# A change to a kernel

A Trainium2 kernel in Tile for eight cores. Each change is traced through the code before it is run; then its result is given, and at the end why.

## The reference

~~~python
import numpy as np
import jax
import jax.numpy as jnp
def _softmax(x, axis=-1):
    return jax.nn.softmax(x, axis=axis)
def _gelu(x):
    return jax.nn.gelu(x, approximate=True)
def _silu(x):
    return jax.nn.silu(x)
def _sigmoid(x):
    return jax.nn.sigmoid(x)
def _layernorm(x, axis=-1, eps=1e-05):
    m = jnp.mean(x, axis=axis, keepdims=True)
    v = jnp.var(x, axis=axis, keepdims=True)
    return (x - m) / jnp.sqrt(v + eps)
def _scatter_add(tgt, idx, src, axis=0):
    return tgt.at[idx].add(src)
def _segment_sum(src, seg, n):
    return jax.ops.segment_sum(src, seg, n)
kernel_name = 'mk_adj_resnorm_d2_adj_r2_a623fd'
def setup_float32(seed: int=0):
    np.random.seed(seed)
    _w = jnp.asarray
    def _rec_inputs():
        import jax
        import jax.numpy as jnp
        _gk = jax.random.key(0)
        x = -0.000929 + 1 * jax.random.normal(jax.random.fold_in(_gk, 1), (8192, 64), jnp.float32)
        _a = jax.random.bernoulli(jax.random.fold_in(_gk, 2), 0.000488281, (8192, 8192))
        _a = jnp.logical_or(_a, jnp.swapaxes(_a, -1, -2))
        _a = jnp.logical_or(_a, jnp.eye(8192, dtype=bool))
        _af = _a.astype(jnp.float32)
        adj = _af
        return (x, adj)
    x, adj = _rec_inputs()
    def _L0_gnn_setup():
        import jax, jax.numpy as jnp
        import numpy as np
        N, D_IN, D_OUT = (8192, 64, 64)
        AVG_DEG = 32.0
        L2_EPS = 1e-12
        key = jax.random.key(0)
        kx, ka, kw, kb = jax.random.split(key, 4)
        X = jax.random.normal(kx, (N, D_IN), dtype=jnp.float32)
        adj = (jax.random.uniform(ka, (N, N)) < AVG_DEG / N).astype(jnp.float32)
        bound = 1.0 / np.sqrt(2 * D_IN)
        W = jax.random.uniform(kw, (2 * D_IN, D_OUT), dtype=jnp.float32, minval=-bound, maxval=bound)
        b = jax.random.uniform(kb, (D_OUT,), dtype=jnp.float32, minval=-bound, maxval=bound)
        return {'X': X, 'adj': adj, 'W': W, 'b': b}
    _L0_gnn_all = _L0_gnn_setup()
    _L0_gnn_in = {k: v for k, v in _L0_gnn_all.items() if k in ('W', 'b')}
    del _L0_gnn_all
    def _L1_gnn_setup():
        import jax, jax.numpy as jnp
        import numpy as np
        N = 8192
        F = 64
        O = 64
        key = jax.random.key(0)
        k1, k2, k3 = jax.random.split(key, 3)
        features = jax.random.normal(k1, (N, F), dtype=jnp.float32)
        adj = jax.random.uniform(k2, (N, N), dtype=jnp.float32)
        W = jax.random.normal(k3, (O, 2 * F), dtype=jnp.float32)
        return {'features': features, 'adj': adj, 'W': W}
    _L1_gnn_all = _L1_gnn_setup()
    _L1_gnn_in = {k: v for k, v in _L1_gnn_all.items() if k in ('W',)}
    del _L1_gnn_all
    return {'x': x, 'adj': adj, 'L0_gnn_W': _L0_gnn_in['W'], 'L0_gnn_b': _L0_gnn_in['b'], 'L1_gnn_W': _L1_gnn_in['W']}
def reference_float32(x, adj, L0_gnn_W, L0_gnn_b, L1_gnn_W):
    import jax
    import jax.numpy as jnp
    def _L0_gnn_ref(X, adj, W, b):
        import jax, jax.numpy as jnp
        import numpy as np
        N, D_IN, D_OUT = (8192, 64, 64)
        AVG_DEG = 32.0
        L2_EPS = 1e-12
        deg = jnp.clip(jnp.sum(adj, axis=1, keepdims=True) + 1.0, 1.0, None)
        h_neigh = (adj @ X + X) / deg
        concat = jnp.concatenate([X, h_neigh], axis=1)
        z = concat @ W + b
        out = jax.nn.relu(z)
        norm = jnp.linalg.norm(out, axis=1, keepdims=True)
        return out / jnp.maximum(norm, L2_EPS)
    def _L1_gnn_ref(features, adj, W):
        import jax, jax.numpy as jnp
        import numpy as np
        N = 8192
        F = 64
        O = 64
        deg = jnp.sum(adj, axis=1, keepdims=True)
        neigh = adj @ features / (deg + 1.0)
        data = jnp.concatenate([features, neigh], axis=-1)
        return data @ W.T
    x = _layernorm(x + _L0_gnn_ref(x, adj, L0_gnn_W, L0_gnn_b), axis=-1)
    x = _layernorm(x + _L1_gnn_ref(x, adj, L1_gnn_W), axis=-1)
    return x
_drawn_inputs = setup_float32
def setup_float32(seed=0):
    import zlib
    import numpy as np
    out = dict(_drawn_inputs(seed))
    spreads = {}
    factors = {'L0_gnn_b': 2.874}
    for name, (base, spread) in spreads.items():
        noise = np.random.default_rng([zlib.crc32(name.encode()), seed]).standard_normal(out[name].shape)
        drawn = base * np.exp(spread * noise) if base else spread * noise
        out[name] = jnp.asarray(drawn.astype(out[name].dtype))
    for name, factor in factors.items():
        out[name] = (out[name] * factor).astype(out[name].dtype)
    return out
def setup_inputs():
    return {k: jnp.asarray(v).astype(jnp.bfloat16) for k, v in setup_float32(0).items()}
def reference(**inputs):
    out = reference_float32(**{k: v.astype(jnp.float32) for k, v in inputs.items()})
    return jax.tree.map(lambda v: v.astype(jnp.bfloat16), out)
~~~

## The kernel

This version passes the check below.

~~~python
from concourse import mybir, masks
import concourse.bass as bass
from concourse.libnrt import PhysicalAddress, get_dma_mask_from_physical, logical_to_physical_core_id
def input_shard_spec():
    return {"adj": (("core_a", "core_b", "hbm"), None), "x": (("core_a", "core_b", "hbm"), None)}
def kernel(tc, ins, outs):
    nc = tc.nc
    bf, f32 = mybir.dt.bfloat16, mybir.dt.float32
    OP = mybir.AluOpType
    AF = mybir.ActivationFunctionType
    x, adj, W0, b0, W1 = (ins[k] for k in ("x", "adj", "L0_gnn_W", "L0_gnn_b", "L1_gnn_W"))
    out = outs[0]
    GROUPS = [list(range(8))]
    NB = 32
    adj_v = adj[:, :].rearrange("(g i rb) (a c) -> rb g a i c", g=4, i=32, rb=8, a=4)
    x_v = x[:, :].rearrange("(p r) f -> p (r f)", p=128)
    out_v = out[:, :].rearrange("(c p r) f -> p c (r f)", c=8, p=128)
    ENG = {mybir.EngineType.DVE, mybir.EngineType.PE, mybir.EngineType.Activation, mybir.EngineType.Pool, mybir.EngineType.SP}
    with (
        tc.tile_pool(name="const", bufs=1) as cp,
        tc.tile_pool(name="ld", bufs=4) as lp,
        tc.tile_pool(name="adjT", bufs=1) as ap_,
        tc.tile_pool(name="work", bufs=3) as wp,
        tc.tile_pool(name="pset", bufs=1, space=bass.MemoryType.PSUM) as pset,
        tc.tile_pool(name="pacc", bufs=2, space=bass.MemoryType.PSUM) as pacc,
        tc.tile_pool(name="pm", bufs=2, space=bass.MemoryType.PSUM) as pm,
    ):
        xo = cp.tile([128, 8, 64], bf, name="xo")
        w0s = cp.tile([64, 2, 64], bf, name="w0s")
        w1r = cp.tile([64, 128], bf, name="w1r")
        bias = cp.tile([128, 64], bf, name="bias")
        nc.sync.dma_start(out=xo[:].rearrange("p t f -> p (t f)"), in_=x_v)
        nc.scalar.dma_start(out=w0s[:], in_=W0[:, :].rearrange("(t k) n -> k t n", t=2))
        eps = cp.tile([128, 1], f32, name="eps")
        warm = cp.tile([128, 1], f32, name="warm")
        nc.vector.memset(eps[:], 1e-5)
        nc.scalar.activation(out=warm[:], in_=eps[:], func=AF.Sqrt)
        yall = [cp.tile([128, 8, 64], bf, name=f"ya{k}") for k in range(8)]
        xw = cp.tile([128, 8, 8, 65], bf, name="xw")
        og = [cp.tile([128, 8, 256], bf, name=f"og{h}") for h in range(2)]
        xwo = cp.tile([128, 8, 65], bf, name="xwo")
        z0 = cp.tile([128, 8, 64], f32, name="z0")
        d2 = cp.tile([128, 8], f32, name="d2")
        e2 = cp.tile([128, 8], f32, name="e2")
        identb = cp.tile([128, 128], bf, name="identb")
        identf = cp.tile([128, 128], f32, name="identf")
        zero = cp.tile([128, 128], bf, name="zero")
        w1c = cp.tile([64, 2, 64], f32, name="w1c")
        ob = [cp.tile([128, 4, 64], bf, name=f"ob{h}") for h in range(2)]
        ms_cm = tc.manual_schedule(engines=ENG)
        ms_cm.__enter__()
        masks.make_identity(nc, identb[:])
        masks.make_identity(nc, identf[:])
        cc_cm = tc.collective(replica_groups=GROUPS, shared_outs=[y[:] for y in yall] + [xw[:], og[0][:], og[1][:]], sems=11)
        cc = cc_cm.__enter__()
        nc.gpsimd.memset(xwo[:, :, 64:65], 1.0)
        nc.vector.memset(zero[:], 0.0)
        xto_p = pset.tile([64, 8, 128], bf, name="xto_p", tag="s0")
        xto = cp.tile([64, 8, 128], bf, name="xto")
        for k in range(8):
            nc.tensor.transpose(out=xto_p[:, k, :], in_=xo[:, k, :], identity=identb[:])
        nc.scalar.copy(out=xto[:, 0:4, :], in_=xto_p[:, 0:4, :])
        nc.vector.tensor_copy(out=xto[:, 4:8, :], in_=xto_p[:, 4:8, :])
        zo_p = [pset.tile([128, 8, 64], f32, name=f"zo_p{t}", tag=f"s{1 + t}") for t in range(2)]
        for t in range(2):
            for k in range(8):
                nc.tensor.matmul(out=zo_p[t][:, k, :], lhsT=xto[:, k, :], rhs=w0s[:, 1 - t, :], start=True, stop=True)
        nc.scalar.copy(out=xwo[:, 0:4, 0:64], in_=zo_p[0][:, 0:4, :])
        nc.vector.tensor_copy(out=xwo[:, 4:8, 0:64], in_=zo_p[0][:, 4:8, :])
        inc = cc.remote_dma_broadcast_einops(
            xw[:].rearrange("p e k f -> p (e k f)"), xwo[:].rearrange("p k f -> p (k f)"), remote_sem=cc.sems[8],
            repeat="R (m e) f -> S (R m) (e f)", sizes={"e": 8},
        )
        cc.wait_inc(cc.sems[8], inc, acquire=[xw[:]])
        nc.scalar.dma_start(out=bias[:], in_=b0[None, :].to_broadcast([128, 64]))
        nc.scalar.dma_start(out=w1r[:], in_=W1[:, :])
        def setup2():
            nc.vector.tensor_tensor(
                out=z0[:], in0=zo_p[1][:], in1=bias[:].unsqueeze(1).to_broadcast([128, 8, 64]), op=OP.add
            )
            wcen = cp.tile([64, 2, 64], f32, name="wcen")
            st, mv = cp.tile([64, 2, 6], f32, name="wst"), cp.tile([64, 2, 2], f32, name="wmv")
            w1p = pm.tile([64, 2, 64], f32, name="w1p", tag="m")
            nc.vector.tensor_copy(out=wcen[:, 0, :], in_=w1r[:, 64:128])
            nc.vector.tensor_tensor(out=wcen[:, 1, :], in0=w1r[:, 0:64], in1=identf[0:64, 0:64], op=OP.add)
            for t in range(2):
                nc.vector.bn_stats(out=st[:, t, :], in_=wcen[:, t, :])
            for t in range(2):
                nc.vector.bn_aggr(out=mv[:, t, :], in_=st[:, t, :])
            for t in range(2):
                nc.vector.tensor_scalar(out=wcen[:, t, :], in0=wcen[:, t, :], scalar1=mv[:, t, 0:1], scalar2=None, op0=OP.subtract)
            for t in range(2):
                nc.tensor.transpose(out=w1p[:, t, :], in_=wcen[:, t, :], identity=identf[0:64, 0:64])
            nc.scalar.copy(out=w1c[:], in_=w1p[:])
            for j in range(4):
                acc2.append(pset.tile([128, 512], f32, name=f"acc2{j}", tag=f"s{j}"))
                nc.tensor.matmul(out=acc2[j][:, 0:128], lhsT=zero[:], rhs=zero[:], start=True, stop=False, skip_group_check=True)
        acc2 = []
        def a2(rb):
            return acc2[rb // 2][:, 64 * (rb % 2):64 * (rb % 2) + 64]
        adjT = [ap_.tile([128, NB, 128], f32, name=f"aT{k}") for k in range(8)]
        aTb = [
            t[:].rearrange("p t i -> p (t i)").bitcast(bf).rearrange("p (t i two) -> p t i two", t=NB, two=2) for t in adjT
        ]
        st8 = [dict() for _ in range(8)]
        def wt(rb, name, shape, dt=f32):
            st8[rb][name] = wp.tile(shape, dt, name=name)
            return st8[rb][name]
        def load_t(rb, g):
            A = lp.tile([128, 1024], f32, name="A")
            nc.sync.dma_start(out=A[:].bitcast(bf), in_=adj_v[rb, g])
            st8[rb][g] = A
        def tr(rb, g, lo=0, hi=NB):
            nc.vector.transpose(
                out=adjT[rb][:, lo:hi, 32 * g:32 * g + 32],
                in_=st8[rb][g][:].rearrange("p (q b) -> p b q", b=NB)[:, lo:hi, :],
            )
        def l1(rb, lo=0, hi=64):
            if lo == 0:
                st8[rb]["acc"] = pacc.tile([128, 65], f32, name="acc")
                nc.tensor.matmul(out=st8[rb]["acc"][:], lhsT=identb[:], rhs=xwo[:, rb, :], start=True, stop=False)
            acc = st8[rb]["acc"]
            for r in range(lo, hi):
                nc.tensor.matmul(
                    out=acc[:], lhsT=aTb[rb][:, r // 2, :, r % 2], rhs=xw[:, r // 8, r % 8, :], start=False, stop=(r == 63)
                )
        def ln_a(rb, fast):
            acc = st8[rb]["acc"]
            d1, z, zr = wt(rb, "d1", [128, 1]), wt(rb, "z", [128, 64]), wt(rb, "zr", [128, 64])
            sq, ss, rn = wt(rb, "sq", [128, 64]), wt(rb, "ss", [128, 1]), wt(rb, "rn", [128, 1])
            nc.vector.tensor_scalar(out=d1[:], in0=acc[:, 64:65], scalar1=1.0, scalar2=None, op0=OP.max)
            nc.vector.scalar_tensor_tensor(out=z[:], in0=z0[:, rb, :], scalar=d1[:], in1=acc[:, 0:64], op0=OP.mult, op1=OP.add)
            nc.scalar.activation(out=zr[:], in_=z[:], func=AF.Relu)
            if fast:
                nc.vector.scalar_tensor_tensor(out=sq[:], in0=z[:], scalar=0.0, in1=z[:], op0=OP.max, op1=OP.mult, accum_out=ss[:])
            else:
                nc.scalar.activation(out=sq[:], in_=zr[:], func=AF.Square, accum_out=ss[:])
            nc.scalar.activation(out=rn[:], in_=ss[:], func=AF.Sqrt)
            nc.scalar.copy(out=d2[:, rb:rb + 1], in_=acc[:, 64:65])
            nc.gpsimd.tensor_scalar(out=e2[:, rb:rb + 1], in0=d2[:, rb:rb + 1], scalar1=d2[:, rb:rb + 1], scalar2=1e-5, op0=OP.mult, op1=OP.mult)
        def ln_b(rb):
            u, n, e1 = wt(rb, "u", [128, 64]), wt(rb, "n", [128, 1]), wt(rb, "e1", [128, 1])
            s = st8[rb]
            nc.vector.scalar_tensor_tensor(out=n[:], in0=s["d1"][:], scalar=1e-12, in1=s["rn"][:], op0=OP.mult, op1=OP.max)
            nc.vector.tensor_scalar(out=e1[:], in0=n[:], scalar1=n[:], scalar2=1e-5, op0=OP.mult, op1=OP.mult)
            nc.vector.scalar_tensor_tensor(out=u[:], in0=xo[:, rb, :], scalar=n[:], in1=s["zr"][:], op0=OP.mult, op1=OP.add)
        def ln_c(rb):
            s = st8[rb]
            st, rs = wt(rb, "st", [128, 6]), wt(rb, "rs", [128, 1])
            nc.vector.bn_stats(out=st[:], in_=s["u"][:].unsqueeze(2).to_broadcast([128, 64, 2]))
            nc.scalar.activation(out=rs[:], in_=st[:, 2:3], func=AF.Sqrt, scale=1.0 / 64, bias=s["e1"][:])
        def ln_d(rb):
            nc.vector.reciprocal(out=st8[rb]["rs"][:], in_=st8[rb]["rs"][:])
        def pe_t(rb):
            ut_p = pm.tile([64, 128], f32, name="ut_p", tag="m")
            nc.tensor.transpose(out=ut_p[:], in_=st8[rb]["u"][:], identity=identf[:])
            ut = wt(rb, "ut", [64, 128])
            nc.scalar.copy(out=ut[:], in_=ut_p[:])
        def pe_y(rb):
            y_p = pm.tile([128, 64], f32, name="y_p", tag="m")
            nc.tensor.matmul(out=y_p[:], lhsT=st8[rb]["ut"][:], rhs=w1c[:, 0, :], start=True, stop=True)
            ymine = wt(rb, "ymine", [128, 64], bf)
            nc.scalar.activation(out=ymine[:], in_=y_p[:], func=AF.Copy, scale=st8[rb]["rs"][:])
            ya = yall[rb]
            inc = cc.remote_dma_broadcast_einops(
                ya[:].rearrange("p e f -> p (e f)"), ymine[:], remote_sem=cc.sems[rb],
                repeat="R (m e) f -> S (R m) (e f)", sizes={"e": 8},
            )
            cc.wait_inc(cc.sems[rb], inc, acquire=[ya[:]])
        def pe_s0(rb):
            rd = wt(rb, "rd", [128, 1])
            nc.gpsimd.tensor_scalar(out=rd[:], in0=st8[rb]["rs"][:], scalar1=d2[:, rb:rb + 1], scalar2=None, op0=OP.mult)
        def pe_s1(rb):
            s_p = pm.tile([128, 64], f32, name="s_p", tag="m")
            nc.tensor.matmul(out=s_p[:], lhsT=st8[rb]["ut"][:], rhs=w1c[:, 1, :], start=True, stop=True)
            own = wt(rb, "own", [128, 64], bf)
            nc.scalar.activation(out=own[:], in_=s_p[:], func=AF.Copy, scale=st8[rb]["rd"][:])
        def pe_s2(rb):
            nc.tensor.matmul(out=a2(rb), lhsT=identb[:], rhs=st8[rb]["own"][:], start=False, stop=False, skip_group_check=True)
        def l2(k, rb):
            for e in range(8):
                r = 8 * e + k
                nc.tensor.matmul(
                    out=a2(rb), lhsT=aTb[rb][:, r // 2, :, r % 2], rhs=yall[k][:, e, :],
                    start=False, stop=(k == 7 and e == 7), skip_group_check=True,
                )
        for rb in range(8):
            for g in range(4):
                load_t(rb, g)
        pid = nc.sync.partition_id()
        def run(kq):
            for k, q in kq:
                l2(k, q)
        done = set()
        for t in range(8):
            p, pp = t - 1, t - 2
            early, was_early = p >= 3, pp >= 3
            todo = [(k, q) for k in range(pp + 1 if t >= 4 else pp) for q in range(p + 1) if (k, q) not in done]
            if t == 7:
                todo, rest = todo[:9], todo[9:] + [(k, 7) for k in range(6)]
            done.update(todo)
            if t == 1:
                setup2()
            if was_early:
                ln_d(pp)
            tr(t, 0)
            if was_early:
                pe_t(pp)
            if p >= 0:
                l1(p, 0, 20)
            if pp >= 0:
                if not was_early:
                    pe_t(pp)
                    ln_d(pp)
            if p >= 0 and not was_early:
                l1(p, 20, 40)
            if pp >= 0:
                pe_y(pp)
                pe_s0(pp)
            if p >= 0:
                l1(p, 20 if was_early else 40, 64)
            tr(t, 1)
            if pp >= 0:
                pe_s1(pp)
                run(todo[:2])
                pe_s2(pp)
            run(todo[2:])
            if p >= 0 and early:
                ln_a(p, p == 6)
            tr(t, 2)
            if p >= 0:
                if early:
                    ln_b(p)
                else:
                    ln_a(p, False)
            if t < 7:
                if early:
                    ln_c(p)
                tr(t, 3)
                if p >= 0 and not early:
                    ln_b(p)
                    ln_c(p)
        for c in range(4):
            tr(7, 3, 8 * c, 8 * c + 8)
            if c == 0:
                ln_c(6)
                pe_t(6)
            l1(7, 16 * c, 16 * c + 16)
        ln_d(6)
        pe_y(6)
        ln_a(7, True)
        run(rest[:5])
        ln_b(7)
        pe_s0(6)
        pe_t(7)
        ln_c(7)
        ln_d(7)
        run(rest[5:7])
        pe_y(7)
        pe_s0(7)
        pe_s1(6)
        first = rest[7:] + [(6, q) for q in range(8)]
        last = [kq for kq in first if kq[1] >= 4]
        first = [kq for kq in first if kq[1] < 4]
        run(first[:2])
        pe_s2(6)
        run(first[2:])
        pe_s1(7)
        n_early = 6
        run(last[:n_early])
        pe_s2(7)
        run([(7, q) for q in range(4)])
        run(last[n_early:])
        run([(7, q) for q in range(4, 8)])
        n2 = [dict() for _ in range(4)]
        def stat(j):
            s = n2[j]
            s["st"] = cp.tile([128, 2, 3], f32, name=f"st2{j}")
            s["rs"] = cp.tile([128, 2], f32, name=f"rs2{j}")
            s["nb"] = cp.tile([128, 2], f32, name=f"nb2{j}")
            nc.vector.bn_stats(
                out=s["st"][:].rearrange("p h c -> p (h c)"), in_=acc2[j][:, 0:128].rearrange("p (h f) -> p f h", h=2)
            )
            for h in range(2):
                nc.scalar.activation(
                    out=s["rs"][:, h:h + 1], in_=s["st"][:, h, 2:3], func=AF.Sqrt, scale=1.0 / 64,
                    bias=e2[:, 2 * j + h:2 * j + h + 1],
                )
        def norm(j):
            s = n2[j]
            nc.vector.reciprocal(out=s["rs"][:], in_=s["rs"][:])
            if j < 3:
                nc.vector.scalar_tensor_tensor(
                    out=s["nb"][:], in0=s["st"][:, :, 1], scalar=-1.0, in1=s["rs"][:], op0=OP.mult, op1=OP.mult
                )
            for h in range(2):
                o = ob[j // 2][:, 2 * (j % 2) + h, :]
                if h == 0 or j == 3:
                    nc.vector.tensor_scalar(
                        out=o, in0=a2(2 * j + h), scalar1=s["st"][:, h, 1:2], scalar2=s["rs"][:, h:h + 1],
                        op0=OP.subtract, op1=OP.mult,
                    )
                else:
                    nc.scalar.activation(
                        out=o, in_=a2(2 * j + h), func=AF.Identity, scale=s["rs"][:, h:h + 1], bias=s["nb"][:, h:h + 1]
                    )
        def send(h):
            for arm in tc.SwitchCoreId([mybir.EngineType.Pool], n=128):
                rank = arm.logical % 8
                dst = logical_to_physical_core_id(arm.logical - rank)
                to = PhysicalAddress.from_phys(dst)
                mask = get_dma_mask_from_physical(int(arm) % 128, dst)
                cc.remote_dma(
                    og[h][:, rank, :], ob[h][:].rearrange("p a f -> p (a f)"), remote_sem=cc.sems[9 + h],
                    pid=to.pnc, routing_id=to.rid, dma_engine_mask=mask,
                )
                if rank == 0:
                    total = sum(
                        bin(get_dma_mask_from_physical(logical_to_physical_core_id(arm.logical + r), dst)).count("1")
                        for r in range(8)
                    )
                    cc.wait_inc(cc.sems[9 + h], total, acquire=[og[h][:]])
        stat(0)
        stat(1)
        norm(0)
        stat(2)
        norm(1)
        send(0)
        stat(3)
        norm(2)
        norm(3)
        send(1)
        cc_cm.__exit__(None, None, None)
        ms_cm.__exit__(None, None, None)
        with tc.If(pid == 0):
            for h in range(2):
                nc.sync.dma_start(out=out_v[:, :, 256 * h:256 * h + 256], in_=og[h][:])
~~~

## The check

Each version is built for the chip and then run in the instruction-level simulator with its race detector on. The run must end, and the outputs must be finite and agree with the reference within bounds. A version can fail by a data race, a semaphore race, a deadlock, NaN or inf, wrong values, a read of memory that it has not written, or a refusal by the build. The simulator fills memory that was never written with NaN and refuses most reads of bytes that still belong to an earlier tile. Tile gives a tile its slot at its first write; tiles of one tag take their slots in the order in which the code first writes them, while other ready work may be reordered; a deadlock over slots is found when the kernel is built.

## Change 1, to the kernel above

~~~diff
--- before.py
+++ after.py
@@ -12,9 +12,9 @@
     out = outs[0]
     GROUPS = [list(range(8))]
     NB = 32
-    adj_v = adj[:, :].rearrange("(g i rb) (a c) -> rb g a i c", g=4, i=32, rb=8, a=4)
-    x_v = x[:, :].rearrange("(p r) f -> p (r f)", p=128)
-    out_v = out[:, :].rearrange("(c p r) f -> p c (r f)", c=8, p=128)
+    adj_v = adj[:, :].rearrange("(hr gp g i l) (a s h c) -> hr l h gp a i g s c", hr=2, gp=2, g=2, i=32, l=4, a=4, s=2, h=2)
+    x_v = x[:, :].rearrange("(h p l) f -> p h (l f)", h=2, p=128)
+    out_v = out[:, :].rearrange("(c h p l) f -> h p c (l f)", c=8, h=2, p=128)
     ENG = {mybir.EngineType.DVE, mybir.EngineType.PE, mybir.EngineType.Activation, mybir.EngineType.Pool, mybir.EngineType.SP}
     with (
         tc.tile_pool(name="const", bufs=1) as cp,
@@ -29,7 +29,7 @@
         w0s = cp.tile([64, 2, 64], bf, name="w0s")
         w1r = cp.tile([64, 128], bf, name="w1r")
         bias = cp.tile([128, 64], bf, name="bias")
-        nc.sync.dma_start(out=xo[:].rearrange("p t f -> p (t f)"), in_=x_v)
+        nc.sync.dma_start(out=xo[:].rearrange("p (h l) f -> p h (l f)", h=2), in_=x_v)
         nc.scalar.dma_start(out=w0s[:], in_=W0[:, :].rearrange("(t k) n -> k t n", t=2))
         eps = cp.tile([128, 1], f32, name="eps")
         warm = cp.tile([128, 1], f32, name="warm")
@@ -106,24 +106,30 @@
         def wt(rb, name, shape, dt=f32):
             st8[rb][name] = wp.tile(shape, dt, name=name)
             return st8[rb][name]
-        def load_t(rb, g):
-            A = lp.tile([128, 1024], f32, name="A")
-            nc.sync.dma_start(out=A[:].bitcast(bf), in_=adj_v[rb, g])
-            st8[rb][g] = A
-        def tr(rb, g, lo=0, hi=NB):
+        def load_t(rb, j):
+            A = lp.tile([128, 2, 2, 256], f32, name="A")
+            for g in range(2):
+                for c in range(2):
+                    nc.sync.dma_start(out=A[:, g, c].bitcast(bf), in_=adj_v[rb // 4, rb % 4, j // 2, j % 2][:, :, g, c])
+            st8[rb][j] = A
+        def tr(rb, j, lo=0, hi=16):
+            h, gp = divmod(j, 2)
             nc.vector.transpose(
-                out=adjT[rb][:, lo:hi, 32 * g:32 * g + 32],
-                in_=st8[rb][g][:].rearrange("p (q b) -> p b q", b=NB)[:, lo:hi, :],
+                out=adjT[rb][:, 16 * h + lo:16 * h + hi, 64 * gp:64 * gp + 64].rearrange("p t (g i) -> p t g i", g=2),
+                in_=st8[rb][j][:].rearrange("p g s (m t) -> p t g (s m)", t=16)[:, lo:hi],
             )
-        def l1(rb, lo=0, hi=64):
-            if lo == 0:
+        def cols(rb, k, e):
+            return aTb[rb][:, 16 * (k // 4) + 2 * e + k % 4 // 2, :, k % 2]
+        def l1(rb, h, lo=0, hi=8):
+            if (h, lo) == (0, 0):
                 st8[rb]["acc"] = pacc.tile([128, 65], f32, name="acc")
                 nc.tensor.matmul(out=st8[rb]["acc"][:], lhsT=identb[:], rhs=xwo[:, rb, :], start=True, stop=False)
             acc = st8[rb]["acc"]
-            for r in range(lo, hi):
-                nc.tensor.matmul(
-                    out=acc[:], lhsT=aTb[rb][:, r // 2, :, r % 2], rhs=xw[:, r // 8, r % 8, :], start=False, stop=(r == 63)
-                )
+            for e in range(lo, hi):
+                for k in range(4 * h, 4 * h + 4):
+                    nc.tensor.matmul(
+                        out=acc[:], lhsT=cols(rb, k, e), rhs=xw[:, e, k, :], start=False, stop=(k == 7 and e == 7)
+                    )
         def ln_a(rb, fast):
             acc = st8[rb]["acc"]
             d1, z, zr = wt(rb, "d1", [128, 1]), wt(rb, "z", [128, 64]), wt(rb, "zr", [128, 64])
@@ -179,9 +185,8 @@
             nc.tensor.matmul(out=a2(rb), lhsT=identb[:], rhs=st8[rb]["own"][:], start=False, stop=False, skip_group_check=True)
         def l2(k, rb):
             for e in range(8):
-                r = 8 * e + k
                 nc.tensor.matmul(
-                    out=a2(rb), lhsT=aTb[rb][:, r // 2, :, r % 2], rhs=yall[k][:, e, :],
+                    out=a2(rb), lhsT=cols(rb, k, e), rhs=yall[k][:, e, :],
                     start=False, stop=(k == 7 and e == 7), skip_group_check=True,
                 )
         for rb in range(8):
@@ -192,86 +197,64 @@
             for k, q in kq:
                 l2(k, q)
         done = set()
+        def todo(t, hf, ky):
+            r = [
+                (k, q) for k in range(ky) for q in range(t + 1)
+                if (k, q) not in done and (q < t or k < 4 * hf)
+            ]
+            return r
+        def pairs(r):
+            done.update(r)
+            run(r)
         for t in range(8):
             p, pp = t - 1, t - 2
-            early, was_early = p >= 3, pp >= 3
-            todo = [(k, q) for k in range(pp + 1 if t >= 4 else pp) for q in range(p + 1) if (k, q) not in done]
-            if t == 7:
-                todo, rest = todo[:9], todo[9:] + [(k, 7) for k in range(6)]
-            done.update(todo)
-            if t == 1:
+            if p >= 0:
+                l1(p, 1)
+            tr(t, 0)
+            if p >= 0:
+                ln_a(p, p >= 4)
+            if pp >= 0:
+                r = todo(p, 2, pp)
+                pairs(r[:max(2, len(r) // 2)])
+            tr(t, 1)
+            if t == 0:
                 setup2()
-            if was_early:
-                ln_d(pp)
-            tr(t, 0)
-            if was_early:
-                pe_t(pp)
-            if p >= 0:
-                l1(p, 0, 20)
+            if p >= 0:
+                ln_b(p)
+                ln_c(p)
+                pe_t(p)
+            l1(t, 0)
+            if p >= 0:
+                pe_y(p)
+            tr(t, 2)
+            if p >= 0:
+                ln_d(p)
+                pe_s0(p)
+                pe_s1(p)
             if pp >= 0:
-                if not was_early:
-                    pe_t(pp)
-                    ln_d(pp)
-            if p >= 0 and not was_early:
-                l1(p, 20, 40)
-            if pp >= 0:
-                pe_y(pp)
-                pe_s0(pp)
-            if p >= 0:
-                l1(p, 20 if was_early else 40, 64)
-            tr(t, 1)
-            if pp >= 0:
-                pe_s1(pp)
-                run(todo[:2])
-                pe_s2(pp)
-            run(todo[2:])
-            if p >= 0 and early:
-                ln_a(p, p == 6)
-            tr(t, 2)
-            if p >= 0:
-                if early:
-                    ln_b(p)
-                else:
-                    ln_a(p, False)
+                pairs(todo(p, 2, pp + 1))
+            if p >= 0:
+                pe_s2(p)
             if t < 7:
-                if early:
-                    ln_c(p)
                 tr(t, 3)
-                if p >= 0 and not early:
-                    ln_b(p)
-                    ln_c(p)
-        for c in range(4):
+        for c in range(2):
             tr(7, 3, 8 * c, 8 * c + 8)
-            if c == 0:
-                ln_c(6)
-                pe_t(6)
-            l1(7, 16 * c, 16 * c + 16)
-        ln_d(6)
-        pe_y(6)
+            l1(7, 1, 4 * c, 4 * c + 4)
         ln_a(7, True)
-        run(rest[:5])
+        r = todo(7, 2, 6)
+        pairs(r)
         ln_b(7)
-        pe_s0(6)
-        pe_t(7)
         ln_c(7)
         ln_d(7)
-        run(rest[5:7])
+        pe_s0(7)
+        r = todo(7, 2, 7)
+        pairs(r[:2])
+        pe_t(7)
         pe_y(7)
-        pe_s0(7)
-        pe_s1(6)
-        first = rest[7:] + [(6, q) for q in range(8)]
-        last = [kq for kq in first if kq[1] >= 4]
-        first = [kq for kq in first if kq[1] < 4]
-        run(first[:2])
-        pe_s2(6)
-        run(first[2:])
         pe_s1(7)
-        n_early = 6
-        run(last[:n_early])
+        pairs(r[2:])
         pe_s2(7)
-        run([(7, q) for q in range(4)])
-        run(last[n_early:])
-        run([(7, q) for q in range(4, 8)])
+        run([(7, q) for q in range(8)])
         n2 = [dict() for _ in range(4)]
         def stat(j):
             s = n2[j]
@@ -334,4 +317,4 @@
         ms_cm.__exit__(None, None, None)
         with tc.If(pid == 0):
             for h in range(2):
-                nc.sync.dma_start(out=out_v[:, :, 256 * h:256 * h + 256], in_=og[h][:])
+                nc.sync.dma_start(out=out_v[h], in_=og[h][:])
~~~

### Trace

1. Hunks in order.
- `adj_v`, `x_v`, `out_v`: a core's 1024 rows become (h p l); adj columns become (a s h c).
- `xo` load: split over h.
- `load_t`/`tr`: tile `A` is [128,2,2,256] f32, filled by four DMAs; the transpose has three free dims.
- `cols`, `l1`, `l2`: new index into `aTb`; `l1` runs in halves over `pacc` tag `acc`.
- Main loop: new order of `setup2`, `l1`, `ln_*`, `pe_*` and pairs. Touches tags `m`, `acc`, `s0`..`s3`, the `wp` tags, sems 0..7.
- Tail and output DMA: reordered; `out_v[h]`.

2. Do the x rows match the received layout? The local row is 512h+4p+l, held at `xo[p, 4h+l]`. The broadcast `"R (m e) f -> S (R m) (e f)"` puts p=8m+e on partition 16R+m. So `xw[16R+m, e, 4h+l]` is node 1024R+512h+32m+4e+l.

3. Do the adj columns match? The column is 2048a+1024s+512h+c with c in 0..511. `adj_v[rb // 4, rb % 4, j // 2, j % 2]` has dims a i g s c, and `[:, :, g, c]` leaves [4,32,512]. The destination `A[:, g, c].bitcast(bf)` is [128,512], 1 KiB per partition. Four of them fill all 4 KiB of `A`, so nothing unwritten is read. Each AP stays inside its tensor.

4. Transpose: `"p g s (m t) -> p t g (s m)"`, t=16. s steps 256 and m steps 16 with count 16, so (s m) merges to step 16, count 32. The input is [128,16,2,32] with steps 1, 512, 16. The output slice is [128,16,2,32] with steps 128, 32, 1. A 32x32 block moves partition 32a+i, free 16s+m to partition 32a+16s+m = 16R+m (R=2a+s), free i. The row position is 64gp+32g+i = p. Is a third free dim legal? The Trainium skill's SBUF page describes an operand as one start address plus step/count pairs in a 4-D layout, with dim 0 giving the partitions; this operand keeps dim 0 plain and is written with three later dims. A limit particular to this instruction is not stated, so a small risk remains.

5. `cols`: f32 index 16m+t holds columns 32m+2t+two. Since 2t+two = 4e+l, t = 2e+l//2 and two = l%2. The code gives `16 * (k // 4) + 2 * e + k % 4 // 2` and `k % 2`. For k=5, e=3: 16+6+0=22, two=1; node offset 512+12+1, matching. `xw[:, e, k, :]` and `yall[k][:, e, :]` agree.

6. Are halves ready when read? `l1(t, 0)` reads t indices 0..15, written by `tr(t,0)` and `tr(t,1)` above it. `l1(p, 1)` at the next trip reads 16..31, written by `tr(p,2)` and `tr(p,3)`. Tail: c=0 writes 16..23 of gp=1 and `l1(7,1,0,4)` reads up to 16+6+1=23; c=1 gives 24..31. Only `(h, lo) == (0, 0)` starts a group, and stop falls on k=7, e=7, the last matmul. The group closes correctly.

7. `acc` slots, two: acc[t] is first written at `l1(t,0)` and takes acc[t-2]'s slot, whose readers are in `ln_a(t-2)` at trip t-1, earlier on DVE and ACT. No cycle. PSUM banks remain 4+2+2=8.

8. `setup2` now runs at t=0. `acc2[0..2]` take the slots of `xto_p`, `zo_p0`, `zo_p1`; the last reader of `zo_p1` is the `z0` add at the head of `setup2`. `z0` exists before `ln_a(0)` at t=1, and `w1c` before `pe_y(0)`. Each acc2 bank is cleared before its first l2 or `pe_s2`.

9. Pair coverage. Trip t=1: p=0, pp=-1, no pairs; `pe_s2(0)` adds onto zeros. Trip t=4: first k<2, q<=3, then k<=2, q<=3; every y(k) named was sent by trip 3. Trip t=7 ends with k<=5, q<=6 done. Tail: `todo(7,2,6)` gives (0..5,7), `todo(7,2,7)` gives (6,0..7), then (7,0..7). Total 42+6+8+8=64, no pair twice. All `pe_s2` calls precede the k=7 stop. This closes.

10. The normalisation chain. `ln_c` writes `rs` as `func=AF.Sqrt, scale=1.0 / 64, bias=s["e1"][:]`, a standard deviation. `ln_d` replaces it in place: `nc.vector.reciprocal(out=st8[rb]["rs"][:], in_=st8[rb]["rs"][:])`. `pe_y` multiplies by it: `scale=st8[rb]["rs"][:]`. Which comes first? The old loop had `ln_d(pp)` before `pe_y(pp)` in both branches, and `ln_d(6)` before `pe_y(6)`. The new loop reads: `ln_b(p)`, `ln_c(p)`, `pe_t(p)`, `l1(t, 0)`, `pe_y(p)`, `tr(t, 2)`, then `ln_d(p)`. At t=1, `ymine` for block 0 is `y_p` times the std. The same holds at t=4 (block 3) and t=7 (block 6). Only block 7 has `ln_d(7)` before `pe_y(7)`.

11. Could the reciprocal still run first? The dependencies follow the traced order: ACT's read in `pe_y` precedes the DVE write, so the write waits for it. It is neither a race nor a choice of schedule. Does the wait deadlock? The ACT read needs `y_p`, which needs `ut`, behind `l1(t,0)` and `tr(t,1)`; all precede `ln_d` on DVE. No cycle. `pe_s0(p)` comes after `ln_d(p)`, so the own term is right.

12. Could the error be harmless? It would need a std near 1. `u = x*n + zr` with n the norm of `zr`, the rectified degree-scaled z. The degree is about 10, z elements about 4 to 5, n about 25, so the std of u is about 25. y should be divided by 25 and is multiplied by 25, an error near 600-fold in seven of eight blocks k. The `l2` matmuls sum these into `a2(rb)`. The final layernorm takes out only a common scale; the neighbour term swamps the own term, and the node weights are also wrong. Values stay in the thousands, finite in bf16 and f32.

13. Output: `ob[h]` holds rb=4h+l in column block l, and `out_v[h]` is [128,8,(l f)]. The shapes match `og[h]`. Remote sends and sems 8..10 are unchanged.

14. Weighing: the three-free-dim transpose is a slight chance of a refusal. The index rewrite, slots, banks and pair counts close. Certain on every schedule is `pe_y(p)` scaling by the square root before `ln_d(p)` inverts it, for row blocks 0 to 6. The forecast is finite but wrong output.

Verdict before the run: it gives wrong values (chance of passing: 3 in 100).

### Result

The version gave wrong values.

~~~text
AssertionError: relative error 1.235210e+00 > 2e-2
assert 1.2352095400524918 < 0.02
~~~

## Trying a fix

Step 10 found this fault. The relative error 1.235210e+00 against the bound 2e-2 fits `ymine` scaled by `rs` before `ln_d(p)` inverts it. The repair must put that reciprocal ahead of `pe_y(p)`, once per block; block 7 already has this order.

~~~diff
--- before.py
+++ after.py
@@ -226,8 +226,8 @@
             l1(t, 0)
             if p >= 0:
+                ln_d(p)
                 pe_y(p)
             tr(t, 2)
             if p >= 0:
-                ln_d(p)
                 pe_s0(p)
                 pe_s1(p)
~~~

The activation in `pe_y(p)` now reads the reciprocal for blocks 0 to 6, and `pe_s0(p)` reads the same value. `ln_d(p)` still runs once, so nothing is inverted twice. On DVE it waits only for the Sqrt of `ln_c(p)`, which ACT reaches without needing `tr(t, 2)`, so no cycle forms. No tile or semaphore count changes. The remaining risk is a wrong index that the large error hid; steps 2 to 5 leave little room. Chance of passing: 93 in 100.

The patched version passed the check.

The pass confirms the cause: with `ln_d(p)` ahead of `pe_y(p)`, the change's row and column maps, halves and pair order agree with the reference; the patched version was not run on a chip. The patch cures the fault. `tr(t, 2)` now follows the reciprocal on DVE, which waits for the Sqrt of `ln_c(p)`. No other place needs mending, since block 7 already had this order.

## Why change 1 failed

The generated dependencies follow the traced order of the calls, so that order fixes which value a read of a tile rewritten in place gets. The original kernel was protected by calling `ln_d(pp)` before `pe_y(pp)` in both branches, and `ln_d(6)` before `pe_y(6)`. A chip would compute the same wrong product, since the semaphores preserve the traced order; that is not run.

The trace in hindsight. The forecast was right, and by the real cause. Step 10 decided it, by setting `pe_y(p)` against `ln_d(p)` in both loops. Step 11 ruled out a lucky schedule, and step 12 judged the size of the error; its sizes are estimates that no run printed.

Recounted: 42+6+8+8=64 pairs, 4+2+2=8 banks, and `cols` for k=5, e=3 gives 22.

The build accepted the three-free-dim transpose that step 4 left open. The patched version keeps that transpose and the new index map and passed the same check, so neither was a second fault there.

To carry over. When a rescheduled loop moves calls around a tile that is rewritten in place (here a standard deviation turned into its reciprocal), check for each reader in every trip whether it is traced on the side of the rewrite whose value it needs. The generated ordering preserves whichever order was written.
